# Output stage regrouped into chunk-wide operations with the bias add on GpSimd; attention stage's accumulator clear moved behind its first step

A Trainium2 kernel in raw Bass, reviewed for correctness before it was run.

## The reference

~~~python
import numpy as np
import jax
import jax.numpy as jnp
def _softmax(x, axis=-1):
    return jax.nn.softmax(x, axis=axis)
def _gelu(x):
    return jax.nn.gelu(x, approximate=True)
def _silu(x):
    return jax.nn.silu(x)
def _sigmoid(x):
    return jax.nn.sigmoid(x)
def _layernorm(x, axis=-1, eps=1e-05):
    m = jnp.mean(x, axis=axis, keepdims=True)
    v = jnp.var(x, axis=axis, keepdims=True)
    return (x - m) / jnp.sqrt(v + eps)
def _scatter_add(tgt, idx, src, axis=0):
    return tgt.at[idx].add(src)
def _segment_sum(src, seg, n):
    return jax.ops.segment_sum(src, seg, n)
kernel_name = 'mk_gnn_preln_d4_gnn_r32_39a372'
def setup_inputs(seed: int=0):
    np.random.seed(seed)
    _w = jnp.asarray
    def _rec_inputs():
        import jax
        import jax.numpy as jnp
        _gk = jax.random.key(seed)
        x = -0.0003713 + 1 * jax.random.normal(jax.random.fold_in(_gk, 1), (3125, 256), jnp.float32)
        src = jax.random.randint(jax.random.fold_in(_gk, 2), (50000,), 0, 3125, jnp.int32)
        dst = jnp.minimum((3125 * jax.random.uniform(jax.random.fold_in(_gk, 3), (50000,)) ** 2.0).astype(jnp.int32), 99999)
        _o = jnp.argsort(dst, stable=True)
        src = src[_o]
        dst = dst[_o]
        edge_attr_64 = 0.000151818 + 1.00006 * jax.random.normal(jax.random.fold_in(_gk, 12), (50000, 64), jnp.float32)
        edge_type_8 = jax.random.randint(jax.random.fold_in(_gk, 14), (50000,), 0, 8, jnp.int32)
        edge_weight = jax.random.uniform(jax.random.fold_in(_gk, 15), (50000,), jnp.float32, 0.0, 4.99999)
        return (x, src, dst, edge_attr_64, edge_type_8, edge_weight)
    x, src, dst, edge_attr_64, edge_type_8, edge_weight = _rec_inputs()
    def _L0_gnn_setup():
        import jax, jax.numpy as jnp
        import numpy as np
        N, E, D_IN, D_OUT = (50000, 50000, 256, 256)
        key = jax.random.key(seed)
        k1, k2, k3, k4, k5, k6 = jax.random.split(key, 6)
        x = jax.random.normal(k1, (N, D_IN), dtype=jnp.float32)
        edge_index = jax.random.randint(k2, (2, E), 0, N, dtype=jnp.int64)
        s = 1.0 / np.sqrt(D_IN)
        W1 = jax.random.uniform(k3, (D_OUT, D_IN), minval=-s, maxval=s, dtype=jnp.float32)
        b1 = jax.random.uniform(k4, (D_OUT,), minval=-s, maxval=s, dtype=jnp.float32)
        W2 = jax.random.uniform(k5, (D_OUT, D_IN), minval=-s, maxval=s, dtype=jnp.float32)
        b2 = jax.random.uniform(k6, (D_OUT,), minval=-s, maxval=s, dtype=jnp.float32)
        return {'x': x, 'W1': W1, 'b1': b1, 'W2': W2, 'b2': b2, 'edge_index': edge_index}
    _L0_gnn_all = _L0_gnn_setup()
    _L0_gnn_in = {k: v for k, v in _L0_gnn_all.items() if k in ('W1', 'b1', 'W2', 'b2')}
    del _L0_gnn_all
    def _L1_gnn_setup():
        import jax, jax.numpy as jnp
        import numpy as np
        N_NODES = 625
        N_EDGES = 10000
        NUM_RELS = 8
        DIM = 256
        BN_EPS = 1e-05
        key = jax.random.key(seed)
        k1, k2, k3, k4, k5 = jax.random.split(key, 5)
        h = jax.random.normal(k1, (N_NODES, DIM), dtype=jnp.float32)
        weight = jax.random.normal(k2, (NUM_RELS, DIM, DIM), dtype=jnp.float32) * 0.05
        gamma = jnp.ones((DIM,), dtype=jnp.float32)
        beta = jnp.zeros((DIM,), dtype=jnp.float32)
        src = jax.random.randint(k3, (N_EDGES,), 0, N_NODES, dtype=jnp.int32)
        dst = jax.random.randint(k4, (N_EDGES,), 0, N_NODES, dtype=jnp.int32)
        rel = jax.random.randint(k5, (N_EDGES,), 0, NUM_RELS, dtype=jnp.int32)
        return {'h': h, 'weight': weight, 'gamma': gamma, 'beta': beta, 'src': src, 'dst': dst, 'rel': rel}
    _L1_gnn_all = _L1_gnn_setup()
    _L1_gnn_in = {k: v for k, v in _L1_gnn_all.items() if k in ('weight', 'gamma', 'beta')}
    del _L1_gnn_all
    def _L2_gnn_setup():
        import jax, jax.numpy as jnp
        import numpy as np
        H = 256
        R = 64
        N = 625
        E = 10000
        CUTOFF_LO = 0.0
        CUTOFF_UP = 5.0
        LN_EPS = 1e-05
        def _layernorm(x, g, b):
            mu = jnp.mean(x, axis=-1, keepdims=True)
            var = jnp.var(x, axis=-1, keepdims=True)
            return (x - mu) * jax.lax.rsqrt(var + LN_EPS) * g + b
        def _cosine_cutoff(r):
            c = 0.5 * (jnp.cos(r * (jnp.pi / CUTOFF_UP)) + 1.0)
            return c * (r < CUTOFF_UP).astype(r.dtype)
        key = jax.random.key(seed)
        ks = jax.random.split(key, 16)
        def xavier(k, shape):
            fan_in, fan_out = (shape[1], shape[0])
            lim = np.sqrt(6.0 / (fan_in + fan_out))
            return jax.random.uniform(k, shape, jnp.float32, -lim, lim)
        x = jax.random.normal(ks[0], (N, H), jnp.float32)
        edge_index = jax.random.randint(ks[1], (2, E), 0, N, jnp.int64)
        edge_weight = jax.random.uniform(ks[2], (E,), jnp.float32, 0.0, CUTOFF_UP)
        edge_attr = jax.random.normal(ks[3], (E, R), jnp.float32)
        return {'x': x, 'edge_index': edge_index, 'edge_weight': edge_weight, 'edge_attr': edge_attr, 'ln_g': jnp.ones((H,), jnp.float32), 'ln_b': jnp.zeros((H,), jnp.float32), 'Wq': xavier(ks[4], (H, H)), 'bq': jnp.zeros((H,), jnp.float32), 'Wk': xavier(ks[5], (H, H)), 'bk': jnp.zeros((H,), jnp.float32), 'Wv': xavier(ks[6], (H, H)), 'bv': jnp.zeros((H,), jnp.float32), 'Wo': xavier(ks[7], (H, H)), 'bo': jnp.zeros((H,), jnp.float32), 'Wdk': xavier(ks[8], (H, R)), 'bdk': jnp.zeros((H,), jnp.float32), 'Wdv': xavier(ks[9], (H, R)), 'bdv': jnp.zeros((H,), jnp.float32)}
    _L2_gnn_all = _L2_gnn_setup()
    _L2_gnn_in = {k: v for k, v in _L2_gnn_all.items() if k in ('ln_g', 'ln_b', 'Wq', 'bq', 'Wk', 'bk', 'Wv', 'bv', 'Wo', 'bo', 'Wdk', 'bdk', 'Wdv', 'bdv')}
    del _L2_gnn_all
    def _L3_gnn_setup():
        import jax, jax.numpy as jnp
        import numpy as np
        N_NODES = 50000
        N_EDGES = 50000
        IN_DIM, OUT_DIM, N_HEADS = (256, 64, 4)
        EPS = 1e-12
        key = jax.random.key(seed)
        k1, k2, k3, k4, k5 = jax.random.split(key, 5)
        h = jax.random.normal(k1, (N_NODES, IN_DIM), dtype=jnp.float32)
        edge_index = jax.random.randint(k2, (2, N_EDGES), 0, N_NODES, dtype=jnp.int32)
        W = jax.random.normal(k3, (IN_DIM, OUT_DIM), dtype=jnp.float32) * 0.05
        Wl = jax.random.normal(k4, (N_HEADS, OUT_DIM), dtype=jnp.float32) * 0.05
        Wr = jax.random.normal(k5, (N_HEADS, OUT_DIM), dtype=jnp.float32) * 0.05
        b = jnp.zeros((OUT_DIM,), dtype=jnp.float32)
        return {'h': h, 'W': W, 'Wl': Wl, 'Wr': Wr, 'b': b, 'edge_index': edge_index}
    _L3_gnn_all = _L3_gnn_setup()
    _L3_gnn_in = {k: v for k, v in _L3_gnn_all.items() if k in ('W', 'Wl', 'Wr', 'b')}
    del _L3_gnn_all
    return {'x': x, 'src': src, 'dst': dst, 'edge_attr_64': edge_attr_64, 'edge_type_8': edge_type_8, 'edge_weight': edge_weight, 'L0_gnn_W1': _L0_gnn_in['W1'], 'L0_gnn_b1': _L0_gnn_in['b1'], 'L0_gnn_W2': _L0_gnn_in['W2'], 'L0_gnn_b2': _L0_gnn_in['b2'], 'L1_gnn_weight': _L1_gnn_in['weight'], 'L1_gnn_gamma': _L1_gnn_in['gamma'], 'L1_gnn_beta': _L1_gnn_in['beta'], 'L2_gnn_ln_g': _L2_gnn_in['ln_g'], 'L2_gnn_ln_b': _L2_gnn_in['ln_b'], 'L2_gnn_Wq': _L2_gnn_in['Wq'], 'L2_gnn_bq': _L2_gnn_in['bq'], 'L2_gnn_Wk': _L2_gnn_in['Wk'], 'L2_gnn_bk': _L2_gnn_in['bk'], 'L2_gnn_Wv': _L2_gnn_in['Wv'], 'L2_gnn_bv': _L2_gnn_in['bv'], 'L2_gnn_Wo': _L2_gnn_in['Wo'], 'L2_gnn_bo': _L2_gnn_in['bo'], 'L2_gnn_Wdk': _L2_gnn_in['Wdk'], 'L2_gnn_bdk': _L2_gnn_in['bdk'], 'L2_gnn_Wdv': _L2_gnn_in['Wdv'], 'L2_gnn_bdv': _L2_gnn_in['bdv'], 'L3_gnn_W': _L3_gnn_in['W'], 'L3_gnn_Wl': _L3_gnn_in['Wl'], 'L3_gnn_Wr': _L3_gnn_in['Wr'], 'L3_gnn_b': _L3_gnn_in['b']}
def reference(x, src, dst, edge_attr_64, edge_type_8, edge_weight, L0_gnn_W1, L0_gnn_b1, L0_gnn_W2, L0_gnn_b2, L1_gnn_weight, L1_gnn_gamma, L1_gnn_beta, L2_gnn_ln_g, L2_gnn_ln_b, L2_gnn_Wq, L2_gnn_bq, L2_gnn_Wk, L2_gnn_bk, L2_gnn_Wv, L2_gnn_bv, L2_gnn_Wo, L2_gnn_bo, L2_gnn_Wdk, L2_gnn_bdk, L2_gnn_Wdv, L2_gnn_bdv, L3_gnn_W, L3_gnn_Wl, L3_gnn_Wr, L3_gnn_b):
    import jax
    import jax.numpy as jnp
    def _L0_gnn_ref(x, W1, b1, W2, b2, edge_index):
        import jax, jax.numpy as jnp
        import numpy as np
        N, E, D_IN, D_OUT = (50000, 50000, 256, 256)
        dst = edge_index[0]
        nbr = edge_index[1]
        n = x.shape[0]
        agg = jax.ops.segment_sum(x[nbr], dst, num_segments=n)
        cnt = jax.ops.segment_sum(jnp.ones((nbr.shape[0],), x.dtype), dst, num_segments=n)
        mean = agg / jnp.maximum(cnt, 1.0)[:, None]
        return x @ W1.T + b1 + mean @ W2.T + b2
    def _L1_gnn_ref(h, weight, gamma, beta, src, dst, rel):
        import jax, jax.numpy as jnp
        import numpy as np
        N_NODES = 625
        N_EDGES = 10000
        NUM_RELS = 8
        DIM = 256
        BN_EPS = 1e-05
        all_h = jnp.einsum('ni,rio->nro', h, weight)
        msg = all_h[src, rel]
        agg = jax.ops.segment_sum(msg, dst, num_segments=h.shape[0])
        mean = jnp.mean(agg, axis=0)
        var = jnp.mean(jnp.square(agg - mean), axis=0)
        out = (agg - mean) * jax.lax.rsqrt(var + BN_EPS) * gamma + beta
        return out
    def _L2_gnn_ref(x, edge_index, edge_weight, edge_attr, ln_g, ln_b, Wq, bq, Wk, bk, Wv, bv, Wo, bo, Wdk, bdk, Wdv, bdv):
        import jax, jax.numpy as jnp
        import numpy as np
        H = 256
        R = 64
        N = 625
        E = 10000
        CUTOFF_LO = 0.0
        CUTOFF_UP = 5.0
        LN_EPS = 1e-05
        def _layernorm(x, g, b):
            mu = jnp.mean(x, axis=-1, keepdims=True)
            var = jnp.var(x, axis=-1, keepdims=True)
            return (x - mu) * jax.lax.rsqrt(var + LN_EPS) * g + b
        def _cosine_cutoff(r):
            c = 0.5 * (jnp.cos(r * (jnp.pi / CUTOFF_UP)) + 1.0)
            return c * (r < CUTOFF_UP).astype(r.dtype)
        src = edge_index[0]
        dst = edge_index[1]
        x_norm = _layernorm(x, ln_g, ln_b)
        q = x_norm @ Wq.T + bq
        k = x_norm @ Wk.T + bk
        v = x_norm @ Wv.T + bv
        dk = jax.nn.silu(edge_attr @ Wdk.T + bdk)
        dv = jax.nn.silu(edge_attr @ Wdv.T + bdv)
        q_i = q[dst]
        k_j = k[src]
        v_j = v[src]
        attn = jnp.sum(q_i * k_j * dk, axis=1)
        attn = jax.nn.silu(attn) * _cosine_cutoff(edge_weight)
        msg = v_j * dv * attn[:, None]
        agg = jax.ops.segment_sum(msg, dst, num_segments=x.shape[0])
        out = agg @ Wo.T + bo
        return x + out
    def _L3_gnn_ref(h, W, Wl, Wr, b, edge_index):
        import jax, jax.numpy as jnp
        import numpy as np
        N_NODES = 50000
        N_EDGES = 50000
        IN_DIM, OUT_DIM, N_HEADS = (256, 64, 4)
        EPS = 1e-12
        N = h.shape[0]
        H = Wl.shape[0]
        x = h @ W
        el = x @ Wl.T
        er = x @ Wr.T
        src, dst = (edge_index[0], edge_index[1])
        e = el[src] + er[dst]
        e = jnp.exp(jax.nn.leaky_relu(e, negative_slope=0.2))
        rowsum = jax.ops.segment_sum(e, src, num_segments=N)
        w = e / jnp.maximum(rowsum, EPS)[src]
        heads = [jax.ops.segment_sum(w[:, hd:hd + 1] * x[dst], src, num_segments=N) for hd in range(H)]
        out = jnp.stack(heads, axis=1)
        out = jax.nn.elu(out + b)
        return out.reshape(N, H * x.shape[1])
    edge_index = jnp.stack([src, dst])
    h = jnp.maximum(_layernorm(x, axis=-1), 0.0)
    x = x + _L0_gnn_ref(h, L0_gnn_W1, L0_gnn_b1, L0_gnn_W2, L0_gnn_b2, edge_index)
    h = jnp.maximum(_layernorm(x, axis=-1), 0.0)
    x = x + _L1_gnn_ref(h, L1_gnn_weight, L1_gnn_gamma, L1_gnn_beta, src, dst, edge_type_8)
    h = jnp.maximum(_layernorm(x, axis=-1), 0.0)
    x = x + _L2_gnn_ref(h, edge_index, edge_weight, edge_attr_64, L2_gnn_ln_g, L2_gnn_ln_b, L2_gnn_Wq, L2_gnn_bq, L2_gnn_Wk, L2_gnn_bk, L2_gnn_Wv, L2_gnn_bv, L2_gnn_Wo, L2_gnn_bo, L2_gnn_Wdk, L2_gnn_bdk, L2_gnn_Wdv, L2_gnn_bdv)
    h = jnp.maximum(_layernorm(x, axis=-1), 0.0)
    x = x + _L3_gnn_ref(h, L3_gnn_W, L3_gnn_Wl, L3_gnn_Wr, L3_gnn_b, edge_index)
    return x
_drawn_inputs = setup_inputs
def setup_inputs(seed=0):
    import zlib
    import numpy as np
    out = dict(_drawn_inputs(seed))
    spreads = {'L1_gnn_gamma': (1.0, 0.2),
     'L1_gnn_beta': (0.0, 0.1),
     'L2_gnn_ln_g': (1.0, 0.2),
     'L2_gnn_ln_b': (0.0, 0.1),
     'L2_gnn_bq': (0.0, 0.1),
     'L2_gnn_bk': (0.0, 0.1),
     'L2_gnn_bv': (0.0, 0.1),
     'L2_gnn_bo': (0.0, 0.384),
     'L2_gnn_bdk': (0.0, 0.1),
     'L2_gnn_bdv': (0.0, 0.1),
     'L3_gnn_b': (0.0, 0.433)}
    factors = {'L3_gnn_Wl': 8.0, 'L3_gnn_Wr': 8.0}
    for name, (base, spread) in spreads.items():
        noise = np.random.default_rng([zlib.crc32(name.encode()), seed]).standard_normal(out[name].shape)
        drawn = base * np.exp(spread * noise) if base else spread * noise
        out[name] = jnp.asarray(drawn.astype(out[name].dtype))
    for name, factor in factors.items():
        out[name] = (out[name] * factor).astype(out[name].dtype)
    return out
~~~

## The kernel before

This version passed the check below.

Parts that the change does not touch are left out, as marked.

~~~python
import numpy as np
import concourse.bass as bass
import concourse.mybir as mybir
from contextlib import ExitStack
P = 128
N_NODES, N_EDGES, D, D_EDGE, N_RELS, HEADS, D_HEAD = 3125, 50000, 256, 64, 8, 4, 64
NODE_TILES = -(-N_NODES // P)
NODE_ROWS = NODE_TILES * P
PAD_NODE = NODE_ROWS - 1
LAST_ROWS = N_NODES - (NODE_TILES - 1) * P
EDGE_COLS = 8 * -(-N_EDGES // (8 * P))
EDGE_ROWS = EDGE_COLS * P
SLOT_TILES = (EDGE_COLS + NODE_TILES - 1) // 8 * 8
SLOTS = SLOT_TILES * P
ROW = D_EDGE + 2
PART_BITS = 10
PART = 1 << PART_BITS
AGG_W = D + HEADS
LN_EPS, BN_EPS, SUM_EPS = 1e-5, 1e-5, 1e-12
U = 8
UH = 16
G = 4
Q4 = UH // G
NK = 5
SCATTER_0 = 21
WORK = 12800
# ... lines 27 to 29 left out
ALU = mybir.AluOpType
ACT = mybir.ActivationFunctionType
AXX = mybir.AxisListType.X
assert PAD_NODE * 2 * P + P < PART * PART
assert EDGE_COLS * P + NODE_TILES * (P - 1) < (SLOT_TILES + 1) * P
BIAS = {}
# ... lines 36 to 40 left out
BIAS_W = _at
# ... lines 42 to 47 left out
class Chip:
# ... lines 49 to 99 left out
    def sb(self, name, shape, dt):
        return self.ctx.enter_context(self.nc.sbuf_tensor(name, shape, dt))
    def ps(self, name, shape, dt):
        return self.ctx.enter_context(self.nc.psum_tensor(name, shape, dt))
    def sem(self, name):
        return self.ctx.enter_context(self.nc.semaphore(name))
# ... lines 106 to 129 left out
class Prep:
    def __init__(self, nc, c, ctx):
        def sb(name, shape, dt=f32):
            return ctx.enter_context(nc.sbuf_tensor(name, shape, dt))
# ... lines 134 to 143 left out
        self.scan3 = self.scan.rearrange("p (b t) -> p b t", b=NODE_TILES)
        agg = c.AGG[:, :, :].rearrange("p a b -> p (a b)")
        cols = [agg[:, k * EDGE_COLS:(k + 1) * EDGE_COLS] for k in range(14)]
        self.src, self.dst, self.typ = (a.bitcast(i32) for a in cols[0:3])
# ... lines 148 to 153 left out
class Ranks:
    def __init__(self, nc, c, prep, n, key, nt, banks):
        self.nc, self.c, self.prep, self.n, self.key, self.nt, self.banks = nc, c, prep, n, key, nt, banks
    def tensor(self, pe):
        nc, c, r = self.nc, self.c, self.prep
        below, all_, ends, tiles = self.banks
        B = NODE_TILES
# ... lines 161 to 168 left out
    def vector(self, v):
        nc, c, r, V = self.nc, self.c, self.prep, self.nc.vector
        below, all_, ends, tiles = self.banks
        B = NODE_TILES
# ... lines 173 to 209 left out
def rank_stage(nc, c, src, dst, typ, wgt, att_rows, prep):
# ... lines 211 to 216 left out
    with nc.Block() as block:
        @block.sync
        def _(sp):
            for into, a in ((prep.w_in, wgt), (prep.dst, dst), (prep.src, src), (prep.typ, typ)):
# ... lines 221 to 271 left out
        def _(v):
            def own(ins):
                v.wait_ge(c.own.sem, c.own(ins))
            V = nc.vector
# ... lines 276 to 281 left out
            own(V.tensor_scalar(tF[1], tF[0], -1.0, 1.0, ALU.mult, ALU.add))
            V.tensor_tensor(tF[0], tF[0], tF[1], ALU.min).then_inc(s_turn, 1)
            own(V.tensor_scalar(tF[3], prep.w_in, 5.0, 0.5, ALU.is_lt, ALU.mult))
            v.wait_ge(s_sin, 1)
# ... lines 286 to 300 left out
                                   op0=ALU.mult, op1=ALU.add)
class Scatter:
    UP, HP = 14, 7
    STEPS = EDGE_COLS // 14
    def __init__(self, nc, c, prep, attr, att_rows, rows, s_row, first, last):
        self.nc, self.c, self.prep, self.attr, self.att_rows, self.rows = nc, c, prep, attr, att_rows, rows
        self.s_row, self.first, self.last = s_row, first, last
        assert EDGE_COLS % self.UP == 0
        self.base = [c.rows_base[k] - 16 * first for k in range(self.UP)]
        self.ix_base = c.ix_base - 2 * first
        for k in range(self.UP):
            c.rows_base[k] += 16 * (last - first)
        c.ix_base += 2 * (last - first)
    def half(self, it, h):
        return range(self.HP * h, self.HP * h + self.HP), at(it * self.UP + self.HP * h, self.HP)
    def landed(self, eng, it, buffers):
        for k in buffers:
            eng.wait_ge(self.c.s_rows[k], it * 16 + self.base[k])
    def loop(self, eng, half):
        for h in range(2):
            half(self.first, h, True)
        with eng.Fori(self.first + 1, self.last) as it:
            for h in range(2):
                half(it, h, False)
    def sync(self, sp, after_first=None):
        def load(it, h, first):
            ks, cols = self.half(it, h)
            if not first:
                self.landed(sp, it, ks)
            sp.dma_start(self.rows[:, ks[0]:ks[-1] + 1, 0:D_EDGE], self.attr[:, cols, :]).then_inc(self.s_row[h], 16)
        self.loop(sp, load)
    def gpsimd(self, p):
        c, prep = self.c, self.prep
        def scatter(it, h, first):
            ks, cols = self.half(it, h)
            if not first:
                self.landed(p, it, ks)
            self.nc.gpsimd.tensor_copy(c.ix[:, ks[0]:ks[-1] + 1], prep.slot_d[:, cols])
            self.nc.gpsimd.tensor_copy(self.rows[:, ks[0]:ks[-1] + 1, D_EDGE:ROW],
                                       prep.carry[:, cols, :]).then_inc(c.s_ix, 1)
            p.wait_ge(self.s_row[h], it * 16 + 16)
            p.wait_ge(c.s_ix, it * 2 + (h + 1 + self.ix_base))
            p.sem_inc(c.s_go, 1)
            for k in ks:
                p.indirect_dma_start(self.att_rows, bass.IndirectOffsetOnAxis(ap=c.ix[:, k:k + 1], axis=0),
                                     self.rows[:, k, :], None).then_inc(c.s_rows[k], 16)
        self.loop(p, scatter)
        self.landed(p, self.last, range(self.UP))
def edge_stage(nc, c, attr, x, weights, att_rows, table, prep, s_row, last):
# ... lines 350 to 364 left out
    with nc.Block() as block:
        @block.sync
        def _(sp):
            scatter.sync(sp)
        @block.gpsimd
        def _(p):
# ... lines 371 to 413 left out
        def _(v):
            V = nc.vector
# ... lines 416 to 493 left out
class GroupNorm:
    STEPS = 8
# ... lines 496 to 508 left out
    def variance(self, v, g):
        V = self.nc.vector
# ... lines 511 to 523 left out
    def scales(self, v, g):
        V = self.nc.vector
# ... lines 526 to 556 left out
class Product:
    TURNS = (0, 1, 0, 1, 7)
    def __init__(self, nc, c, name, carve, chunks):
# ... lines 560 to 566 left out
        self.s_ev = [c.sem(f"s_{name}_ev{q}") for q in range(len(chunks))]
    def loop(self, eng, body):
        last = NODE_TILES // NK - 1
        body(0, True)
# ... lines 571 to 590 left out
    def tensor(self, pe, ready=None):
        ready = ready or self.s_h
        self.turn(pe, 0, 0, ready)
        def body(it, first):
            for k in range(NK):
                i = it * NK + k
# ... lines 597 to 601 left out
    def take(self, eng, name, it, i, k):
        for q, (_, n, who, f) in enumerate(self.chunks):
            if who == name:
                eng.wait_ge(self.s_mm[q], i + 1)
                f(eng, it, i, k, self.c.bank[self.banks[q][k]][:, 0:n]).then_inc(self.s_ev[q], 1)
    def ahead(self, eng, name, begin, n, between=None):
        for i in range(n):
            begin(0, i, i)
        def body(it, first):
            for k in range(NK):
                i = it * NK + k
# ... lines 613 to 618 left out
    def scalar(self, act, make, before=None, between=None):
        def begin(g, i, k):
            if before and k == 0:
                before(g)
# ... lines 623 to 625 left out
    def vector(self, v, between=None):
        def begin(g, i, k):
            v.wait_ge(self.s_tp, i + 1)
            self.nc.vector.tensor_copy(self.hT[:, k, :, :].rearrange("p a b -> p (a b)"),
# ... lines 630 to 636 left out
class Store:
# ... lines 638 to 641 left out
    def free(self, eng, it, k):
        wait(eng, self.s[k], it * 16 + self.base)
    def sync(self, sp):
        with sp.Fori(0, NODE_TILES // NK) as it:
            for k in range(NK):
# ... lines 647 to 655 left out
class LayerZero:
# ... lines 657 to 664 left out
    def keep_x(self, v, it, i, k, ps):
        V, x = self.nc.vector, self.c.X[:, at(i), :]
        V.tensor_tensor(x, ps.unsqueeze(1), x, ALU.add).then_inc(self.s_x, 1)
        v.wait_ge(self.s_x, i + 1)
        return V.tensor_tensor(x, x, self.b12.unsqueeze(1), ALU.add)
# ... lines 670 to 674 left out
    def vector(self, v):
        self.nc.vector.tensor_tensor(self.b12, self.c.b("b1"), self.c.b("b2"), ALU.add).then_inc(self.s_b, 1)
        self.norm.vector(v, self.c.X)
        v.wait_ge(self.s_b, 1)
        self.prod.vector(v)
    def scalar(self, act):
# ... lines 681 to 687 left out
def node_stage_1(nc, c, table, prep, attr, att_rows, s_row, first):
# ... lines 689 to 696 left out
    PB = 4
# ... lines 698 to 718 left out
    with nc.Block() as block:
        @block.vector
        def _(v):
            nc.vector.tensor_scalar(cinv[:], c.AGG[:, :, D], 1.0, None, ALU.max).then_inc(s_c, 1)
            v.wait_ge(s_c, 1)
            nc.vector.reciprocal(cinv[:], cinv[:]).then_inc(s_c, 1)
# ... lines 725 to 729 left out
            V = nc.vector
# ... lines 731 to 771 left out
def batch_norm_stage(nc, c):
# ... lines 773 to 777 left out
    with nc.Block() as block:
# ... lines 779 to 792 left out
        def _(act):
            act.wait_ge(s_sum, 1)
            nc.scalar.mul(neg_mean, c.bank[0][:, 0:D], -1.0 / N_NODES).then_inc(s_nm, 1)
            for g, (i0, i1) in enumerate(chunks):
                act.wait_ge(s_cen, g + 1)
                nc.scalar.activation(sq[:, i0:i1, :], c.AGG[:, i0:i1, 0:D], ACT.Square).then_inc(s_sq, 1)
            act.wait_ge(s_sum, 2)
            nc.scalar.activation(scale, c.bank[1][:, 0:D], ACT.Sqrt, bias=c.eps[:, 2:3],
# ... lines 801 to 807 left out
        def _(v):
# ... lines 809 to 813 left out
            for i0, i1 in chunks:
                a = c.AGG[:, i0:i1, 0:D]
                nc.vector.tensor_tensor(a, a, rows(neg_mean), ALU.add).then_inc(s_cen, 1)
            v.wait_ge(s_std, 1)
# ... lines 818 to 820 left out
            scaled = []
            for i0, i1 in chunks:
                a = c.AGG[:, i0:i1, 0:D]
                scaled.append(c.own(nc.vector.tensor_tensor(a, a, rows(scale), ALU.mult)))
            for (i0, i1), done in zip(chunks, scaled):
                v.wait_ge(c.own.sem, done)
                x = c.X[:, i0:i1, :]
                nc.vector.tensor_tensor(x, x, c.AGG[:, i0:i1, 0:D], ALU.add)
def node_stage_2(nc, c, table):
    cv = Carve(c.work)
    out = cv(NK, 2 * D)
    H = c.AGG
# ... lines 833 to 842 left out
    def row(k):
        return q[:, k, :].unsqueeze(1)
    def parts_scalar(act):
        def f(it, k):
# ... lines 847 to 872 left out
    with nc.Block() as block:
# ... lines 874 to 882 left out
        def _(p):
            def rows_and_x(it, k):
# ... lines 885 to 891 left out
                p.sem_inc(c.s_go, 1)
                nc.gpsimd.tensor_tensor(x, x, c.b("bo").unsqueeze(1), ALU.add)
            with p.Fori(0, NODE_TILES // NK) as it:
                for k in range(NK):
# ... lines 896 to 910 left out
        def _(pe):
            prod.tensor(pe, s_hn)
        @block.sync
        def _(sp):
            store.sync(sp)
class HeadProduct(Product):
    def second(self, pe, i, k):
        wlr, n, _, _ = self.chunks[1]
        pe.wait_ge(self.s_ev[0], i + 1)
        self.bank_free(pe, 1, i, k)
        self.nc.tensor.matmul(self.c.bank[self.banks[1][k]][:, 0:n], self.xT[0:D_HEAD, k, :], wlr, start=True,
                              stop=True).then_inc(self.s_mm[1], 1)
    def products(self, pe, i, k):
        w = self.chunks[0][0]
        self.bank_free(pe, 0, i, k)
        for z in range(2):
            mm = self.nc.tensor.matmul(self.c.bank[self.banks[0][k]][0:D_HEAD, 0:P], w[:, z, :], self.hT[:, k, z, :],
                                       start=(z == 0), stop=(z == 1))
        mm.then_inc(self.s_mm[0], 1)
# ... lines 930 to 946 left out
def node_stage_3(nc, c, table):
    cv = Carve(c.work)
    xT = cv(NK, P)
    out = cv(NK, D_HEAD + 2 * HEADS)
    s_el = c.sem("s_n3_el")
    norm = Norm(nc, c)
    def add_x(v, it, i, k, ps):
        return nc.vector.tensor_tensor(c.X[:, at(i), :], ps.unsqueeze(1), c.X[:, at(i), :], ALU.add)
    def keep_xT(act, it, i, k, ps):
        return nc.scalar.copy(xT[0:D_HEAD, k, :], ps[0:D_HEAD, :])
    def keep_rows(act, it, i, k, ps):
        store.free(act, it, k)
        return nc.scalar.copy(out[:, k, :], ps)
    back = Product(nc, c, "n3o", cv, [(c.wo, D, "dve", add_x)])
    prod = HeadProduct(nc, c, "n3", cv, [(c.w3, P, "act", keep_xT),
                                         (c.wlr[:, :], D_HEAD + 2 * HEADS, "act", keep_rows)])
    prod.xT = xT
    store = Store(c, lambda k: out[:, k, 0:D_T3], table, [prod.s_ev[1], s_el])
    with nc.Block() as block:
# ... lines 966 to 978 left out
        def _(act):
            back.scalar(act, lambda i, o: nc.scalar.copy(o, flat(c.AGG[:, at(i), 0:D])))
            norm.scalar(act)
            norm.ready(act)
            prod.scalar(act, normed(nc, c, c.X, ACT.Relu))
        @block.tensor
        def _(pe):
            back.tensor(pe)
            prod.tensor(pe)
        @block.gpsimd
        def _(p):
            with p.Fori(0, NODE_TILES // NK) as it:
                for k in range(NK):
                    i = it * NK + k
                    p.wait_ge(prod.s_ev[1], i + 1)
                    nc.gpsimd.tensor_copy(c.EL[:, at(i), :], out[:, k, D_T3:D_T3 + HEADS].unsqueeze(1)).then_inc(s_el, 1)
        @block.sync
        def _(sp):
            store.sync(sp)
def output_stage(nc, c, out):
    cv = Carve(c.work)
    CH = NK
    low = cv(2, CH * D)
    rinv = c.sb("rinv", [P, NODE_TILES, HEADS], f32)
    s_low, s_exp, s_y, s_o = c.sem("s_out_low"), c.sem("s_out_exp"), c.sem("s_out_y"), c.sem("s_out_dma")
    n_ch = NODE_TILES // CH
    with nc.Block() as block:
        @block.vector
        def _(v):
            def own(ins):
                v.wait_ge(c.own.sem, c.own(ins))
            V = nc.vector
            own(V.tensor_scalar(rinv[:, :, :], c.AGG[:, :, D:D + HEADS], SUM_EPS, None, ALU.max))
            own(V.reciprocal(rinv[:, :, :], rinv[:, :, :]))
            def begin(g):
                y = c.AGG[:, g * CH:(g + 1) * CH, 0:D]
                for i in range(g * CH, (g + 1) * CH):
                    yh = c.AGG[:, i, 0:D].rearrange("p (h d) -> p h d", h=HEADS)
                    own(V.tensor_tensor(yh, yh, rinv[:, i, :].unsqueeze(2).broadcast_to([P, HEADS, D_HEAD]),
                                        ALU.mult))
                    own(V.tensor_tensor(yh, yh, c.b("b3").unsqueeze(1).broadcast_to([P, HEADS, D_HEAD]), ALU.add))
                if g >= 2:
                    v.wait_ge(s_y, g - 1)
                V.tensor_scalar(low[:, g % 2, :].rearrange("p (a b) -> p a b", a=CH), y, 0.0, None,
                                ALU.min).then_inc(s_low, 1)
            def end(g):
                y = c.AGG[:, g * CH:(g + 1) * CH, 0:D]
                x = c.X[:, g * CH:(g + 1) * CH, :]
                e = low[:, g % 2, :].rearrange("p (a b) -> p a b", a=CH)
                v.wait_ge(s_exp, g + 1)
                own(V.scalar_tensor_tensor(out=y, in0=y, scalar=0.0, in1=e, op0=ALU.max, op1=ALU.add))
                V.scalar_tensor_tensor(out=x, in0=y, scalar=-1.0, in1=x, op0=ALU.add, op1=ALU.add).then_inc(s_y, 1)
            begin(0)
            for g in range(n_ch):
                if g + 1 < n_ch:
                    begin(g + 1)
                end(g)
        @block.scalar
        def _(act):
            for g in range(n_ch):
                act.wait_ge(s_low, g + 1)
                nc.scalar.activation(low[:, g % 2, :], low[:, g % 2, :], ACT.Exp).then_inc(s_exp, 1)
        @block.sync
        def _(sp):
            for g in range(n_ch):
                sp.wait_ge(s_y, g + 1)
                full = CH if g < n_ch - 1 else CH - 1
                r0 = g * CH * P
                sp.dma_start(out[r0:r0 + full * P, :].rearrange("(i p) d -> p i d", p=P),
                             c.X[:, g * CH:g * CH + full, :]).then_inc(s_o, 16)
            sp.dma_start(out[(NODE_TILES - 1) * P:N_NODES, :], c.X[0:LAST_ROWS, NODE_TILES - 1, :]).then_inc(s_o, 16)
            sp.wait_ge(s_o, 16 * (n_ch + 1))
class Gather:
    def __init__(self, nc, c, idx, table, rows, n=U):
        self.nc, self.c, self.idx, self.table, self.rows, self.n = nc, c, idx, table, rows, n
        self.s, self.s_ix, self.s_go = c.s_rows, c.s_ix, c.s_go
        self.base, self.ix_base = list(c.rows_base), c.ix_base
        for k in range(n):
            c.rows_base[k] += 16 * (SLOT_TILES // n)
        c.ix_base += SLOT_TILES // G
    def issue(self, p, k):
        p.indirect_dma_start(self.rows(k), None, self.table,
# ... lines 1061 to 1065 left out
    def gpsimd(self, p, s_used):
        n = self.n
        def body(it, first):
            for k in range(n):
                if k % G == 0:
# ... lines 1071 to 1074 left out
                self.issue(p, k)
        body(0, True)
        with p.Fori(1, SLOT_TILES // n) as it:
            body(it, False)
    def landed(self, eng, it, k):
        eng.wait_ge(self.s[k], it * 16 + (16 + self.base[k]))
def edge_loop(eng, body, n=U):
    last = SLOT_TILES // n - 1
    body(0, True, False)
    with eng.Fori(1, last) as it:
        body(it, False, False)
    body(last, False, True)
class Group:
    def __init__(self, it, q, ahead=0):
# ... lines 1089 to 1093 left out
    def at8(self, j):
        return self.it * (UH // U) + self.q // (U // G), G * self.q % U + j
    def tile(self, j):
        return self.it * UH + G * self.q + j
def sum_stage(nc, c, name, idx, lo, nt, table, counted):
    W = D + 1 if counted else D
    cv = Carve(c.work)
    rows, onehot = cv(U, W), cv(U, P)
    s_0, s_oh, s_mm, s_add = c.sem(f"s_{name}_zero"), c.sem(f"s_{name}_oh"), c.sem(f"s_{name}_mm"), c.sem(f"s_{name}_add")
    gather = Gather(nc, c, idx, table, lambda k: rows[:, k, 0:D])
    with nc.Block() as block:
# ... lines 1105 to 1115 left out
        def _(pe):
            pe.wait_ge(s_0, 2)
            def body(it, first, last):
                for k in range(U):
                    t = it * U + k
                    gather.landed(pe, it, k)
                    pe.wait_ge(s_oh, t + 1)
                    wait(pe, s_add, t - G + 1)
                    nc.tensor.matmul(c.bank[k % G][:, 0:W], onehot[:, k, :], rows[:, k, :], start=True,
                                     stop=True).then_inc(s_mm, 1)
            edge_loop(pe, body)
        @block.vector
        def _(v):
            V = nc.vector
            if counted:
                V.memset(rows[:, :, D:W], 1.0).then_inc(s_0, 1)
            else:
                v.sem_inc(s_0, 1)
            V.memset(c.AGG[:, :, :], 0.0).then_inc(s_0, 1)
            regs = [v.alloc_register(f"{name}_nt{k}") for k in range(U)]
            def build(t, k):
# ... lines 1137 to 1139 left out
            v.wait_ge(s_0, 2)
            def body(it, first, last):
                v.load(regs, nt[0:1, at(it * U, U)])
                for k in range(U):
# ... lines 1144 to 1146 left out
                    if not (last and k + G >= U):
                        build(t + G, (k + G) % U)
                    wait(v, s_add, t)
                    sums = c.AGG[:, at(node_tile), 0:W]
                    V.tensor_tensor(sums, c.bank[k % G][:, 0:W].unsqueeze(1), sums, ALU.add).then_inc(s_add, 1)
            edge_loop(v, body)
def attention_stage(nc, c, table, att_rows):
    cv = Carve(c.work)
    kv = c.wrel[:, :, :].rearrange("p a (b c) -> p (a b) c", c=2 * D)
    assert 2 * N_RELS * D == U * 2 * D
    dkv = cv(G, 2 * D)
    prod, scratch = cv(2, D), cv(D)
    msg = cv(U, D)
    att = cv(UH, ROW)
    attT, nodeT = cv(2, G, P), cv(2, G, P, dt=bf16)
    onehot = cv(UH, P, dt=bf16)
    weighted = cv(G, P)
    dot, act_dot, weight = cv(UH), cv(UH), cv(UH)
    assert cv.n <= Q3_AT
    s_att = [c.sem(f"s_l2_att{q}") for q in range(Q4)]
    (s_0, s_oh, s_tr, s_cp, s_dk, s_q, s_si, s_t1, s_dot, s_msg, s_msg_v, s_sd, s_w, s_wo, s_mm, s_add) = (
        c.sem(f"s_l2_{n}") for n in ("zero", "oh", "tr", "cp", "dk", "q", "si", "t1", "dot", "msg", "msg_v", "sd", "w",
                                     "wo", "mm", "add"))
    gather = Gather(nc, c, c.idx_d2, table, lambda k: kv[:, k, :])
    b_oT = c.bank[0][:, 0:G * P // 2].bitcast(bf16).rearrange("p (a b) -> p a b", a=G)
    b_aT, b_d, b_q, b_m = c.bank[1], (c.bank[2], c.bank[3]), (c.bank[4], c.bank[5]), (c.bank[6], c.bank[7])
    def steps(eng, step):
        def body(it, first, last):
            for q in range(Q4):
                step(it, q)
        step(0, -1)
        edge_loop(eng, body, UH)
    def message_made(eng, g, j):
        if j == G - 1:
            wait(eng, s_msg_v, g + 1)
        else:
            wait(eng, s_msg, g * (G - 1) + (j + 1))
    with nc.Block() as block:
        @block.gpsimd
        def _(p):
            def message(it8, k, gathers):
                t, g, j = it8 * U + k, it8 * (U // G) + k // G, k % G
                if j < G - 1:
                    gather.landed(p, it8, k)
                    p.wait_ge(s_si, t + 1)
                    wait(p, s_mm, t - U + 1)
                    nc.gpsimd.tensor_tensor(msg[:, k, :], kv[:, k, D:2 * D], dkv[:, j, D:2 * D],
                                            ALU.mult).then_inc(s_msg, 1)
                if gathers:
                    if k % G == 0:
                        p.wait_ge(gather.s_ix, it8 * (U // G) + (gather.ix_base + U // G + k // G + 1))
                    p.wait_ge(s_t1, t + 1)
                    message_made(p, g, j)
                    p.sem_inc(gather.s_go, 1)
                    gather.issue(p, k)
            for k in range(U):
# ... lines 1203 to 1211 left out
            for k in range(U):
                message(last, k, False)
        @block.sync
        def _(sp):
            def load(it, q):
# ... lines 1217 to 1220 left out
            for q in range(Q4):
                load(0, q)
            with sp.Fori(1, SLOT_TILES // UH) as it:
                for q in range(Q4):
                    load(it, q)
        @block.tensor
        def _(pe):
            pe.wait_ge(s_0, 1)
            regs = [pe.alloc_register(f"l2_pe_nt{k}") for k in range(UH)]
            def turn(a):
                if not a.lives:
                    return
                pe.wait_ge(s_oh, a.tile(0) + G)
# ... lines 1234 to 1240 left out
            def dots(a, j):
                if not a.lives:
                    return
                t = a.tile(j)
                if j == 0:
                    pe.wait_ge(s_cp, a.g + 1)
                    if a.q == 0:
                        pe.load(regs, c.nt_d[0:1, at(a.it * UH, UH)])
                wait(pe, s_si, t - 1)
                nc.tensor.matmul(b_d[j % 2][:, :], attT[0:D_EDGE + 1, a.q % 2, j, :], c.wd[:, :], start=True,
# ... lines 1251 to 1257 left out
            def sums(a, j):
                if not a.lives:
                    return
                t = a.tile(j)
                pe.wait_ge(s_wo, t + 1)
                message_made(pe, a.g, j)
                wait(pe, s_add, t)
                nc.tensor.matmul(b_m[j % 2][:, 0:D], weighted[:, j, :], msg[:, a.slots[j] % U, :], start=True,
                                 stop=True).then_inc(s_mm, 1)
            turn(Group(0, 0))
            def step(it, q):
                dots(Group(it, q, 1), 0)
                sums(Group(it, q, -1), 2)
# ... lines 1271 to 1276 left out
                sums(Group(it, q), 1)
            steps(pe, step)
            for j in (2, 3):
                sums(Group(SLOT_TILES // UH - 1, Q4 - 1), j)
        @block.scalar
        def _(act):
# ... lines 1283 to 1291 left out
            def silu(a, j):
                if not a.lives:
                    return
                t = a.tile(j)
# ... lines 1296 to 1299 left out
            def silu_dot(a):
                if not a.lives:
                    return
                act.wait_ge(s_dot, a.tile(0) + G)
# ... lines 1304 to 1306 left out
            def weigh(a, j):
# ... lines 1308 to 1310 left out
                wait(act, s_mm, a.tile(j) - G + 1)
                k = a.slots[j]
                nc.scalar.activation(weighted[:, j, :], onehot[:, k, :], ACT.Copy,
                                     scale=weight[:, k:k + 1]).then_inc(s_wo, 1)
            act.wait_ge(s_0, 1)
            copy(Group(0, 0))
            def step(it, q):
                silu(Group(it, q, 1), 0)
                silu_dot(Group(it, q))
                silu(Group(it, q, 1), 1)
                weigh(Group(it, q), 0)
                a = Group(it, q, 3)
                if a.lives:
                    it8, k = a.at8(0)
                    gather.copy_indices(act, it8, k // G)
                copy(Group(it, q, 2))
                silu(Group(it, q, 1), 2)
                weigh(Group(it, q), 1)
                silu(Group(it, q, 1), 3)
                weigh(Group(it, q), 2)
                weigh(Group(it, q), 3)
            steps(act, step)
        @block.vector
        def _(v):
            V = nc.vector
            V.memset(attT[D_EDGE:D_EDGE + 1, :, :, :], 1.0).then_inc(s_0, 1)
            V.memset(c.AGG[:, :, :], 0.0).then_inc(s_add, 1)
            regs = [v.alloc_register(f"l2_nt{k}") for k in range(UH)]
            def build(a, j):
                if not a.lives:
                    return
                wait(v, s_wo, a.tile(j) - UH + 1)
                V.tensor_scalar(onehot[:, a.slots[j], :], c.iota_b[:], c.lo_d[:, at(a.tile(j))], None,
                                ALU.is_equal).then_inc(s_oh, 1)
            def q_times_k(a, j):
                if not a.lives:
                    return
                t = a.tile(j)
                it8, k = a.at8(j)
                gather.landed(v, it8, k)
                v.wait_ge(s_q, t + 1)
                wait(v, s_dot, t - 1)
                V.tensor_tensor(prod[:, j % 2, :], b_q[j % 2][:, 0:D], kv[:, k, 0:D], ALU.mult).then_inc(s_t1, 1)
            def times_dk(a, j):
                if not a.lives:
                    return
                t, k = a.tile(j), a.slots[j]
                v.wait_ge(s_si, t + 1)
                v.wait_ge(s_t1, t + 1)
                wait(v, s_sd, a.g - Q4 + 1)
                wait(v, s_dot, t)
                V.tensor_tensor_reduce(scratch, prod[:, j % 2, :], dkv[:, j, 0:D], 1.0, 0.0, ALU.mult,
                                       ALU.add, dot[:, k:k + 1]).then_inc(s_dot, 1)
            def message(a, j):
# ... lines 1365 to 1367 left out
                wait(v, s_mm, a.tile(j) - U + 1)
# ... lines 1369 to 1374 left out
                V.tensor_tensor(weight[:, s0:s1], act_dot[:, s0:s1], att[:, s0:s1, D_EDGE], ALU.mult).then_inc(s_w, 1)
            def add(a, j):
                if not a.lives:
                    return
                t = a.tile(j)
                node_tile = v.snap(regs[a.slots[j]], min_val=0, max_val=NODE_TILES - 1)
                v.wait_ge(s_mm, t + 1)
                v.wait_ge(s_add, t + 1)
                o = c.AGG[:, at(node_tile), 0:D]
                V.tensor_tensor(o, b_m[j % 2][:, 0:D].unsqueeze(1), o, ALU.add).then_inc(s_add, 1)
            for q in range(2):
                for j in range(G):
                    build(Group(0, q), j)
            def step(it, q):
                for j in range(G):
                    q_times_k(Group(it, q, 1), j)
                    add(Group(it, q, -1), j + 1) if j < 3 else add(Group(it, q), 0)
                    if j == 2 and q == 0:
                        v.load(regs, c.nt_d[0:1, at(it * UH, UH)])
                    build(Group(it, q, 3), j)
                    times_dk(Group(it, q, 1), j)
                    if j == 0:
                        weights(Group(it, q))
                message(Group(it, q, 1), G - 1)
            steps(v, step)
            for j in (1, 2, 3):
                add(Group(SLOT_TILES // UH - 1, Q4 - 1), j)
def head_stage(nc, c, table):
    cv = Carve(c.work)
    rows, msg, onehot, nodeT = cv(UH, D_T3), cv(UH, AGG_W), cv(UH, P), cv(2, G, P)
    z, z2 = cv(2, G, HEADS), cv(2, G, HEADS)
    s_0, s_oh, s_tr, s_cp, s_el, s_z, s_lk, s_e, s_msg, s_mm, s_add = (
        c.sem(f"s_l3_{n}") for n in ("zero", "oh", "tr", "cp", "el", "z", "lk", "e", "msg", "mm", "add"))
    gather = Gather(nc, c, c.idx_s, table, lambda k: rows[:, k, :], UH)
    b_oT, b_el, b_m = (c.bank[0], c.bank[1]), (c.bank[2], c.bank[3]), c.bank[4:8]
    def steps(eng, step):
        def body(it, first, last):
            for q in range(Q4):
                step(it, q)
        edge_loop(eng, body, UH)
    with nc.Block() as block:
        @block.gpsimd
        def _(p):
            gather.gpsimd(p, s_msg)
        @block.tensor
        def _(pe):
            regs = [pe.alloc_register(f"l3_pe_nt{k}") for k in range(UH)]
            def turn(a):
                if not a.lives:
                    return
                pe.wait_ge(s_oh, a.tile(0) + G)
# ... lines 1426 to 1429 left out
            def el(a):
                if not a.lives:
                    return
                if a.q == 0:
                    pe.load(regs, c.nt_s[0:1, at(a.it * UH, UH)])
                pe.wait_ge(s_cp, a.g + 1)
                wait(pe, s_z, a.g - 1)
                for j, k in enumerate(a.slots):
                    node_tile = pe.snap(regs[k], min_val=0, max_val=NODE_TILES - 1)
                    mm = nc.tensor.matmul(b_el[a.q % 2][:, j * HEADS:(j + 1) * HEADS], nodeT[:, a.q % 2, j, :],
                                          c.EL[:, at(node_tile), :], start=True, stop=True)
                mm.then_inc(s_el, 1)
            def sums(a):
                for j, k in enumerate(a.slots):
                    pe.wait_ge(s_msg, a.tile(j) + 1)
                    wait(pe, s_add, a.tile(j) - G + 1)
# ... lines 1446 to 1449 left out
            el(Group(0, 0))
            def step(it, q):
                el(Group(it, q, 1))
                turn(Group(it, q, 2))
                sums(Group(it, q))
            steps(pe, step)
        @block.scalar
        def _(act):
# ... lines 1458 to 1474 left out
            exp(Group(0, 0))
            def step(it, q):
                copy(Group(it, q, 2))
                exp(Group(it, q, 1))
                if not isinstance(it, int) or it < SLOT_TILES // UH - 1:
                    gather.copy_indices(act, it + 1, q)
            steps(act, step)
        @block.vector
        def _(v):
            V = nc.vector
            V.memset(c.AGG[:, :, :], 0.0).then_inc(s_0, 1)
            v.wait_ge(s_0, 1)
            regs = [v.alloc_register(f"l3_nt{k}") for k in range(UH)]
            def build(a, j):
                if not a.lives:
                    return
                wait(v, s_mm, a.tile(j) - UH + 1)
                V.tensor_scalar(onehot[:, a.slots[j], :], c.iota_f[:], c.lo_s[:, at(a.tile(j))], None,
                                ALU.is_equal).then_inc(s_oh, 1)
            def leaky(a):
# ... lines 1495 to 1498 left out
                v.wait_ge(s_el, a.g + 1)
                V.tensor_tensor(z[:, a.q % 2, :, :], b_el[a.q % 2][:, 0:G * HEADS].rearrange("p (a b) -> p a b", a=G),
                                rows[:, a.slots[0]:a.slots[-1] + 1, D_HEAD:D_T3], ALU.add).then_inc(s_z, 1)
                v.wait_ge(s_z, a.g + 1)
                wait(v, s_e, a.g - 1)
                V.scalar_tensor_tensor(out=z2[:, a.q % 2, :, :], in0=z[:, a.q % 2, :, :], scalar=0.2,
                                       in1=z[:, a.q % 2, :, :], op0=ALU.mult, op1=ALU.max).then_inc(s_lk, 1)
            def message(a, j):
                v.wait_ge(s_e, a.g + 1)
                k = a.slots[j]
                V.tensor_tensor(msg[:, k, 0:D].rearrange("p (h d) -> p h d", h=HEADS),
                                rows[:, k, 0:D_HEAD].unsqueeze(1).broadcast_to([P, HEADS, D_HEAD]),
                                msg[:, k, D:AGG_W].unsqueeze(2).broadcast_to([P, HEADS, D_HEAD]),
                                ALU.mult).then_inc(s_msg, 1)
            def add(a, j):
# ... lines 1514 to 1516 left out
                v.wait_ge(s_mm, a.tile(j) + 1)
                wait(v, s_add, a.tile(j))
                o = c.AGG[:, at(node_tile), :]
                V.tensor_tensor(o, b_m[j][:, 0:AGG_W].unsqueeze(1), o, ALU.add).then_inc(s_add, 1)
            for q in range(3):
                for j in range(G):
                    build(Group(0, q), j)
            leaky(Group(0, 0))
            def step(it, q):
                for j in range(G):
                    message(Group(it, q), j)
                    add(Group(it, q, -1), j)
                    if j == G - 1 and q == 0:
                        v.load(regs, c.nt_s[0:1, at(it * UH, UH)])
                    build(Group(it, q, 3), j)
                    if j == 1:
                        leaky(Group(it, q, 1))
            steps(v, step)
            for j in range(G):
                add(Group(SLOT_TILES // UH - 1, Q4 - 1), j)
def program(nc, src, dst, typ, wgt, attr, x, w12, wrel, wqkv, wo, wd, w3, wlr, bias, out):
    def dram(name, shape):
        return nc.dram_tensor(name, shape, f32, kind="Internal").ap()
# ... lines 1540 to 1542 left out
    with ExitStack() as ctx:
        c = Chip(nc, ctx)
        weights = [(c.w12[:, :, :], w12.rearrange("(z p) n -> p z n", p=P)),
# ... lines 1546 to 1548 left out
                   (c.wd[:, :], wd), (c.w3[:, :, :], w3.rearrange("(z p) n -> p z n", p=P)),
                   (c.wlr[:, :], wlr), (c.bias[:, :], bias.broadcast_to([P, BIAS_W]))]
        s_row = [c.sem(f"s_row{h}") for h in range(2)]
        with ExitStack() as ctx2:
# ... lines 1553 to 1564 left out
def kernel(x, src, dst, edge_attr_64, edge_type_8, edge_weight, L0_gnn_W1, L0_gnn_b1, L0_gnn_W2, L0_gnn_b2,
# ... lines 1566 to 1594 left out
    aps = {k: nc.dram_tensor("in_" + k, a.shape, mybir.dt.from_np(a.dtype), kind="ExternalInput").ap()
           for k, a in ins.items()}
    out = nc.dram_tensor("out_0", (N_NODES, D), f32, kind="ExternalOutput").ap()
# ... lines 1598 to 1602 left out
~~~

## The change

The output stage should issue fewer Vector instructions. Each chunk of five node tiles is scaled by `rinv` in one four-dimensional multiply, GpSimd adds the bias `b3`, and the Vector engine runs two chunks ahead so that it need not wait for GpSimd or for the exponential. In the attention stage the clear of `c.AGG` moves behind the first pipeline step, so that the first products start without waiting for a large memset. An unused argument of `Scatter.sync` is dropped.

~~~diff
--- before.py
+++ after.py
@@ -321,9 +321,9 @@
             half(self.first, h, True)
         with eng.Fori(self.first + 1, self.last) as it:
             for h in range(2):
                 half(it, h, False)
-    def sync(self, sp, after_first=None):
+    def sync(self, sp):
         def load(it, h, first):
             ks, cols = self.half(it, h)
             if not first:
                 self.landed(sp, it, ks)
@@ -1000,9 +1000,12 @@
     CH = NK
     low = cv(2, CH * D)
     rinv = c.sb("rinv", [P, NODE_TILES, HEADS], f32)
     s_low, s_exp, s_y, s_o = c.sem("s_out_low"), c.sem("s_out_exp"), c.sem("s_out_y"), c.sem("s_out_dma")
+    s_m, s_b = c.sem("s_out_mean"), c.sem("s_out_bias")
     n_ch = NODE_TILES // CH
+    def heads(g):
+        return c.AGG[:, g * CH:(g + 1) * CH, 0:D].rearrange("p i (h d) -> p i h d", h=HEADS)
     with nc.Block() as block:
         @block.vector
         def _(v):
             def own(ins):
@@ -1010,30 +1013,40 @@
             V = nc.vector
             own(V.tensor_scalar(rinv[:, :, :], c.AGG[:, :, D:D + HEADS], SUM_EPS, None, ALU.max))
             own(V.reciprocal(rinv[:, :, :], rinv[:, :, :]))
             def begin(g):
-                y = c.AGG[:, g * CH:(g + 1) * CH, 0:D]
-                for i in range(g * CH, (g + 1) * CH):
-                    yh = c.AGG[:, i, 0:D].rearrange("p (h d) -> p h d", h=HEADS)
-                    own(V.tensor_tensor(yh, yh, rinv[:, i, :].unsqueeze(2).broadcast_to([P, HEADS, D_HEAD]),
-                                        ALU.mult))
-                    own(V.tensor_tensor(yh, yh, c.b("b3").unsqueeze(1).broadcast_to([P, HEADS, D_HEAD]), ALU.add))
+                i0, i1 = g * CH, (g + 1) * CH
+                yh = heads(g)
+                V.tensor_tensor(yh, yh, rinv[:, i0:i1, :].unsqueeze(3).broadcast_to([P, CH, HEADS, D_HEAD]),
+                                ALU.mult).then_inc(s_m, 1)
+            def middle(g):
+                v.wait_ge(s_b, g + 1)
                 if g >= 2:
                     v.wait_ge(s_y, g - 1)
-                V.tensor_scalar(low[:, g % 2, :].rearrange("p (a b) -> p a b", a=CH), y, 0.0, None,
-                                ALU.min).then_inc(s_low, 1)
+                V.tensor_scalar(low[:, g % 2, :].rearrange("p (a b) -> p a b", a=CH),
+                                c.AGG[:, g * CH:(g + 1) * CH, 0:D], 0.0, None, ALU.min).then_inc(s_low, 1)
             def end(g):
                 y = c.AGG[:, g * CH:(g + 1) * CH, 0:D]
                 x = c.X[:, g * CH:(g + 1) * CH, :]
                 e = low[:, g % 2, :].rearrange("p (a b) -> p a b", a=CH)
                 v.wait_ge(s_exp, g + 1)
                 own(V.scalar_tensor_tensor(out=y, in0=y, scalar=0.0, in1=e, op0=ALU.max, op1=ALU.add))
                 V.scalar_tensor_tensor(out=x, in0=y, scalar=-1.0, in1=x, op0=ALU.add, op1=ALU.add).then_inc(s_y, 1)
             begin(0)
+            begin(1)
+            middle(0)
             for g in range(n_ch):
+                if g + 2 < n_ch:
+                    begin(g + 2)
                 if g + 1 < n_ch:
-                    begin(g + 1)
+                    middle(g + 1)
                 end(g)
+        @block.gpsimd
+        def _(p):
+            for g in range(n_ch):
+                p.wait_ge(s_m, g + 1)
+                nc.gpsimd.tensor_tensor(heads(g), heads(g), c.b("b3").unsqueeze(1).unsqueeze(1).broadcast_to(
+                    [P, CH, HEADS, D_HEAD]), ALU.add).then_inc(s_b, 1)
         @block.scalar
         def _(act):
             for g in range(n_ch):
                 act.wait_ge(s_low, g + 1)
@@ -1169,14 +1182,16 @@
                                      "wo", "mm", "add"))
     gather = Gather(nc, c, c.idx_d2, table, lambda k: kv[:, k, :])
     b_oT = c.bank[0][:, 0:G * P // 2].bitcast(bf16).rearrange("p (a b) -> p a b", a=G)
     b_aT, b_d, b_q, b_m = c.bank[1], (c.bank[2], c.bank[3]), (c.bank[4], c.bank[5]), (c.bank[6], c.bank[7])
-    def steps(eng, step):
+    def loop_steps(eng, step):
         def body(it, first, last):
             for q in range(Q4):
                 step(it, q)
+        edge_loop(eng, body, UH)
+    def steps(eng, step):
         step(0, -1)
-        edge_loop(eng, body, UH)
+        loop_steps(eng, step)
     def message_made(eng, g, j):
         if j == G - 1:
             wait(eng, s_msg_v, g + 1)
         else:
@@ -1333,9 +1348,8 @@
         @block.vector
         def _(v):
             V = nc.vector
             V.memset(attT[D_EDGE:D_EDGE + 1, :, :, :], 1.0).then_inc(s_0, 1)
-            V.memset(c.AGG[:, :, :], 0.0).then_inc(s_add, 1)
             regs = [v.alloc_register(f"l2_nt{k}") for k in range(UH)]
             def build(a, j):
                 if not a.lives:
                     return
@@ -1395,9 +1409,11 @@
                     times_dk(Group(it, q, 1), j)
                     if j == 0:
                         weights(Group(it, q))
                 message(Group(it, q, 1), G - 1)
-            steps(v, step)
+            step(0, -1)
+            V.memset(c.AGG[:, :, :], 0.0).then_inc(s_add, 1)
+            loop_steps(v, step)
             for j in (1, 2, 3):
                 add(Group(SLOT_TILES // UH - 1, Q4 - 1), j)
 def head_stage(nc, c, table):
     cv = Carve(c.work)
~~~

## The check

The check is the build for the chip, then a run in the instruction-level simulator with its race detector on. The run must end, and the outputs must be finite and agree with the reference within bounds. The ways it can end:

A. it passes
B. a data race: two accesses to the same memory (SBUF, PSUM or DRAM) that nothing orders, a PSUM bank conflict among them
C. a semaphore race: a wait that different increments can meet, or an increment or clear that is not ordered with a wait and can change what the wait sees
D. deadlock or hang: instructions wait on each other for ever, whether the build finds the cycle, the simulator stops, or the run times out
E. NaN or inf turns up in an output or on the way
F. wrong values: finite, but they differ from the reference by more than the check allows
G. a read of memory that was never written or still holds another tile's data, or an access out of bounds
H. the build refuses the kernel: no space, an operand or instruction that the hardware rules do not allow, or a check of the builder such as low-precision accumulation
I. the chip stops the program with an error

## The review, before the run

**Output stage, ownership of AGG columns 0:D of chunk g.** There are four accesses.
- `begin(g)` on Vector scales in place and raises `s_m`.
- GpSimd runs `p.wait_ge(s_m, g + 1)`, adds `b3` in place and raises `s_b`.
- `middle(g)` runs `v.wait_ge(s_b, g + 1)` and reads.
- `end(g)` waits for `s_exp`, which follows `s_low` from `middle(g)`, then rewrites `y`.

Every handoff has its own semaphore. `s_m` is raised only by Vector and `s_b` only by GpSimd, each in program order, so a count names one chunk.

The removed `own` waits sat between the multiply, the add and the min. `s_m` and `s_b` now cover both edges. `rinv` is finished before the first `begin`, through `own(V.reciprocal(...))`. That wait also orders the read of columns D:D+4.

Two `begin` calls may be in flight together. Chunk g starts at element 1300·g and its last touched element is 1300·g + 1295, so chunks are disjoint. GpSimd's consecutive adds are disjoint for the same reason, so they need no wait between cores.

**Trip counts.** `n_ch` = 25 // 5 = 5. The Vector order is b0 b1 m0 | b2 m1 e0 | b3 m2 e1 | b4 m3 e2 | m4 e3 | e4.
- `begin`, `middle` and `end` each run five times, and GpSimd and ScalarE loop five times.
- `middle(2)` waits for `s_y` ≥ 1 after e0, `middle(3)` for 2 after e1, and `middle(4)` for 3 after e2. No wait precedes its producer.
- `middle(g)` needs `s_b` = g + 1, hence `begin(g)`, which is always issued earlier. There is no cycle.

**`low[:, g % 2, :]`.** Its rewrite waits for `s_y` ≥ g − 1, so `end(g-2)` has read it. That `end` had already waited for the exponential that wrote it.

**`c.X` and the store.** `s_y` still comes from the second operation of `end`, and the sync loop is unchanged.

**Shapes.** `heads(g)` is [P, 5, 4, 64] with free steps 260, 64, 1. `rinv` becomes [P, 5, 4, 1] with free steps 4, 1, 0, and `b3` has 0, 0, 1. That is three free dimensions. The Trainium skill, "DVE: scalar operands, raw-bit mode, write accounting and state across instructions", gives this instruction layout three 3-D patterns, and partitions are counted separately. Everything is fp32 in SBUF from partition 0, and GpSimd touches no PSUM. The arithmetic order, scale then bias, is kept.

**Attention stage, moved memset.** The first live `add` is tile 0, in `step(0, 0)` at j = 3. Its `v.wait_ge(s_add, t + 1)` asks for 1, which only the memset gives. The memset is issued before `loop_steps`, so program order and the semaphore agree. Total increments and their order on `s_add` are unchanged.

In `step(0, -1)` both `add` calls name negative groups, which the `lives` test should drop. The rest writes `prod`, `scratch`, `dot`, `onehot` and `msg`, none of them AGG, and does not read AGG either.

**Deadlock through the later increment.** PE's `wait(pe, s_add, t)` first asks for 1 at tile 1, inside `sums(Group(0, 0), 1)`, after PE's own prologue step. Vector's prologue needs the gathered rows, `s_q`, `s_si`, `s_t1` and `s_dot` for group 0 only. Its `s_mm` and `s_wo` thresholds are negative there: 3 − 8 + 1, and at most 11 − 16 + 1. So it does not need any `sums`. PE runs tile 0 into PSUM, which does not involve AGG. PE and ScalarE still call `steps`, whose expansion is identical.

**Earlier users of AGG.** They lie behind a Block boundary, so a later clear is no less ordered.

**Small items.** `after_first` was unused in the body; a caller outside the shown lines that still passes it would fail. Two more semaphores are held to the end of the kernel. A rough count, near 150 of 256 on the core, of which some are reserved, leaves room.

**Least trust.** The four-dimensional operands, above all the GpSimd add with two zero steps, are the newest instruction form here. The dimension count says they fit.

Chances: A 91%, B 3%, C 1%, D 1%, E 0.5%, F 1%, G 0.5%, H 1.5%, I 0.5%.

Forecast: A.

## The result

The version passed the check.

## Which parts matter

Each of these was run through the same check:

- the change without its part at lines 1014 to 1036 (from `y = c.AGG[:, g * CH:(g + 1) * CH, 0:D]`) of the kernel before: passed the check
- the change without its part at lines 1337 to 1399 (from `V.memset(c.AGG[:, :, :], 0.0).then_inc(s_add, 1)`) of the kernel before: passed the check

## Why

The full version passed. It also passed in one run without the regrouped output stage and in another without the moved memset, so neither part needs the other. No run removed a single wait, so the failures described below are read from the code and were not run.

**AGG columns 0:D in the output stage.** A chunk passes from Vector to GpSimd and back.
- `begin(g)` ends in `.then_inc(s_m, 1)`, and GpSimd starts with `p.wait_ge(s_m, g + 1)`.
- GpSimd's add ends in `.then_inc(s_b, 1)`, and `middle(g)` starts with `v.wait_ge(s_b, g + 1)`.

Each semaphore has one producing engine that works in chunk order, so the value g + 1 can only mean chunk g. The kernel before ordered the same three steps with `own`. The two semaphores replace both of those waits.

Without the wait on `s_b`, the minimum would read a chunk that GpSimd may still be writing, which is a data race (not run).

**Two chunks ahead.** Vector may scale chunk 1 while GpSimd works on chunk 0, and chunk 2 while GpSimd works on chunk 1; `begin(2)` stands behind `middle(0)`, which waits for GpSimd's chunk 0. `heads(g)` covers elements 1300·g to 1300·g + 1295 of a partition, so the chunks share no bytes. The columns that hold the head sums are read only for `rinv`, before `begin(0)`.

**Order of the Vector calls.** With `n_ch` = 5 the order is b0 b1 m0, then b2 m1 e0, b3 m2 e1, b4 m3 e2, m4 e3, e4.
- The wait `v.wait_ge(s_y, g - 1)` is met by the last `end` in front of it: `middle(2)` needs one increment, which `end(0)` gives.
- The same wait protects `low[:, g % 2, :]`, because `end(g-2)` is the last reader of that half.
- Asking for g instead would hang: `middle(2)` would need `end(1)`, which stands behind it on the same engine (not run).

**The moved memset.** Tile 0 is the first live accumulation. It waits with `v.wait_ge(s_add, t + 1)`, that is for 1, and only the memset can give that increment. The memset stands between `step(0, -1)` and `loop_steps(v, step)`, so it is issued before that wait. Between one add and the next, this wait or an explicit drain is needed even on one engine: the Trainium skill, "VectorE: DVE Perf Modes", says that the pipeline drain does not make a same-engine read after a write safe.

`step(0, -1)` names only negative groups in its `add` calls, so nothing accumulates before the clear. This rests on the test `if not a.lives`, whose definition is among the lines left out.

Placing the memset behind `loop_steps` would leave Vector waiting in the loop for an increment from its own later code (not run).

**TensorE's view of `s_add`.** `wait(pe, s_add, t)` asks for 1 at tile 1 and for t in general. Tile t uses bank `b_m[j % 2]`, last read by the add of tile t − 2, which is increment number t when the memset is counted first. The memset is still first, so the counts keep their meaning. Vector's prologue step asks for no `sums` result in the lines shown, so no cycle closes.

**Instruction form.** The multiply and GpSimd's add use operands with three free dimensions and zero steps. The pass shows that the build accepts them on both engines.

**Not settled.** The runs do not show that every wait is necessary, nor whether either part saves time. A run that keeps the regrouping but returns the bias add to Vector was not made.

## On a chip

The pass leaves open what the new overlap is worth on a chip. The Trainium skill, "SBUF — State Buffer", says that a Vector instruction with two SBUF inputs and a GpSimd instruction that reads SBUF exclude each other for a whole instruction, and Vector's multiplies and its operations in `end` are of that kind beside GpSimd's add.

## The review in hindsight

The forecast was right. Two steps decided it. The first was the written-out order "b0 b1 m0 | b2 m1 e0 | …", which showed that each wait on `s_y` has its `end`, and each wait on `s_b` the `begin(g)` that GpSimd needs, in front of it. The second was the finding that the first live `add` asks for an `s_add` of 1, "which only the memset gives". The runs with one part left out agree with treating the two areas as independent.

One support was thinner than it sounded. The review named the GpSimd add with two zero steps as the place of least trust, then closed it with "The dimension count says they fit". The layout it cited belongs to Vector instructions, so for GpSimd the dimension limit was assumed; the build settled it. The figure "near 150 of 256" semaphores was likewise an estimate over code that is partly left out.

## What to carry to other kernels

When a step moves from one engine to another, replace each same-engine wait around it by one semaphore per direction, each raised by a single engine in chunk order, and write out the full call order with numbers to see that no wait needs, directly or through another engine, an instruction that stands behind it. When an initial clear is moved later, find the first wait that its increment satisfies and check that the clear is still issued before it on its own engine, and that no access meant to follow the clear now comes before it. Then check that it is still the first increment of that semaphore, since other engines count from it.
